# A change to a kernel

A Trainium2 kernel in raw Bass. Each change is traced through the code before it is run; then its result is given, and at the end why.

## The inputs

From the reference program:

~~~python
kernel_name = 'mk_conv_preact_d4_conv_nchw64_r2_9d4c15'
~~~

The reference program's inputs, by name, type and shape:

~~~text
x: float32 [2, 32, 64, 64]
L0_conv_conv_w: float32 [32, 32, 3, 3]
L0_conv_off_w: float32 [18, 32, 3, 3]
L0_conv_off_b: float32 [18]
L0_conv_mask_w: float32 [9, 32, 3, 3]
L0_conv_mask_b: float32 [9]
L0_conv_gamma: float32 [32]
L0_conv_beta: float32 [32]
L1_conv_weight: float32 [32, 32, 1, 1]
L1_conv_alpha_x: float32 []
L1_conv_alpha_w: float32 []
L2_conv_offset_w: float32 [18, 32, 3, 3]
L2_conv_offset_b: float32 [18]
L2_conv_deform_w: float32 [32, 32, 3, 3]
L2_conv_deform_b: float32 [32]
L3_conv_w1: float32 [32, 32]
L3_conv_b1: float32 [32]
L3_conv_w2: float32 [32, 32]
L3_conv_b2: float32 [32]
L3_conv_w3: float32 [32, 32]
L3_conv_b3: float32 [32]
~~~

## The kernel

This version passes the check below. Parts that the changes do not touch are left out, as marked.

~~~python
import concourse.bass as bass
from concourse import mybir
from contextlib import ExitStack
F32 = mybir.dt.float32
BF16 = mybir.dt.bfloat16
I32 = mybir.dt.int32
U32 = mybir.dt.uint32
ALU = mybir.AluOpType
ACT = mybir.ActivationFunctionType
AXIS_X = mybir.AxisListType.X
B, C, H, W = 2, 32, 64, 64
N = H * W
TAPS = 9
P = 128
TILES = N // P
GRID = H + 1
PITCH = W + 2
QPIX = -(-GRID * PITCH // P) * P
QTILES = QPIX // P
BLK = 512
NBLK = N // BLK
CORNERS = 4
# ... lines 23 to 30 left out
SLOTS = 4
# ... lines 32 to 38 left out
DENSE_TILES = 11
GATHERED = (TILES - DENSE_TILES, TILES)
FIRST_OF = (0, GATHERED[0])
STEPS = DENSE * TAPS
TILE_AT = {n: i for i, n in enumerate(n for n in range(1, STEPS - 1) if n not in (5, 7, 14, 21))}
PAIRS = TILES // 2
KEY_QUADS = TILES // 4
FIRST_MERGED = 4
MERGED = (PAIRS - FIRST_MERGED) // 2
MAXIMA = 32
# ... lines 49 to 52 left out
FIRST_FILLS = 16
FILLS_BESIDE = [[0, 1, 2], [3, 4, 5], [6, 7, 8], [9, 10], [11, 12], [13, 14], [15], []]
# ... lines 55 to 60 stand in the diff
    ctx = ExitStack()
    with ctx:
        def sb(name, shape, dt=F32):
            return ctx.enter_context(nc.sbuf_tensor(name, shape, dt))
        def sem(name):
            return ctx.enter_context(nc.semaphore(name))
# ... lines 67 to 72 left out
        x_of = [xs[C * b:C * b + C, :] for b in range(B)]
# ... lines 74 to 76 left out
        at = 2 * TAPS * CHUNK
# ... lines 78 to 90 left out
        scratch = sb("scratch", [P, 4096])
        work = sb("probs_and_weighted", [P, 4 * BLK + CORNERS * TAPS * C])
        keys = [work[:, KEY_QUADS * P * b:KEY_QUADS * P * (b + 1)] for b in range(B)]
        weighted = work[:, 4 * BLK:4 * BLK + CORNERS * TAPS * C]
        tile_data = sb("tile_data", [P, SLOTS * TAPS * CORNERS * C + B * TILES * TAPS * CORNERS])
        gathered = tile_data[:, 0:SLOTS * TAPS * CORNERS * C].rearrange("p (u n) -> p u n", u=SLOTS)
        corner_w = tile_data[:, SLOTS * TAPS * CORNERS * C:].rearrange("p (t k) -> p t k", t=B * TILES)
        q_rep = (y_all[:, 0:N], arena[:, 0:N])
# ... lines 99 to 105 stand in the diff
        conv_stats = sb("conv_stats", [B * C, NBLK, 6])
        row_w = tile_data[:, SLOTS * TAPS * CORNERS * C:]
        row_dist = tile_data[:, 0:B * TILES * TAPS * ROWS4].rearrange("p (n j) -> p n j", j=ROWS4)
        first_row = work[:, 0:TILES * TAPS].rearrange("p (t k) -> p t k", t=TILES)
        in_rows = work[:, TILES * TAPS:(B + 1) * TILES * TAPS]
        in_rows_off = work[:, (B + 1) * TILES * TAPS:(2 * B + 1) * TILES * TAPS]
# ... lines 112 to 121 left out
        ones = sb("ones", [P, P])
# ... lines 123 to 143 left out
        psum = ctx.enter_context(nc.psum_tensor("psum", [P, 8, BLK], F32))
# ... lines 145 to 155 left out
        pos, floor_i, floor_f, above = ([y_all[:, N * b + k * CO:N * b + (k + 1) * CO] for b in range(B)] for k in range(4))
        floor_i = [f.bitcast(I32) for f in floor_i]
# ... lines 158 to 163 stand in the diff
        band_int = band_int.bitcast(I32)
        chunk = 3 * BLK
        band_x, band_id = ([y_all[:, (2 * u + k) * chunk:(2 * u + k + 1) * chunk].rearrange("p (t n) -> p t n", t=3)
                            for u in range(2)] for k in range(2))
        conv_parts = scratch[0:3 * C, 2 * chunk:2 * chunk + BLK]
        band_sel = scratch[:, 0:2 * chunk].rearrange("p (u j n) -> p u j n", u=2, j=BAND_PAIRS)
        band_prod = work[:, 0:chunk].rearrange("p (m n) -> p m n", m=ROW_SETS)
# ... lines 171 to 175 left out
        f3 = [flat_quads[:, at:at + values].rearrange("p (t c) -> p t c", t=TILES)
              for at in (0, B * QPIX - values)]
        probs = flat_quads[:, values:values + 2 * 4 * BLK].rearrange("p (u n) -> p u n", u=2)
# ... lines 179 to 215 left out
        parts_added = sem("conv_parts_added"); dense_read = sem("dense_read")
        gathers = [sem(f"gathers_{u}") for u in range(SLOTS)]
        tile_steps = sem("tile_steps"); samples = sem("samples_ready"); turned = sem("samples_turned")
        vals_and_weights = sem("vals_and_weights_ready"); first_weights = sem("first_weights_taken"); outs = sem("outs_done"); outs_read = sem("outs_read")
# ... lines 220 to 223 left out
        g3_ready = sem("g3_ready"); filled = sem("bank_filled"); high_taken = sem("high_taken"); fill_read = sem("fill_read")
        weights_spread = sem("weights_spread"); rest_cols = sem("rest_columns"); q_ready = sem("q_ready")
# ... lines 226 to 232 stand in the diff
                            if (dy == 1 or sy == 0) and (dx == 1 or sx == 0)]) for sy in range(2) for sx in range(2)]
        N_CONST = 16 * (9 * DEFORMS + 11)
        NM_STEPS, SUM_STEPS = 5, 6
        def lin(n, scale=1, off=0):
            var, step, start = n
            if isinstance(var, int):
                return (var * step + start) * scale + off
            return var * (step * scale) + (start * scale + off)
        def wait(eng, semaphore, value):
            if not isinstance(value, int) or value > 0:
                eng.wait_ge(semaphore, value)
        NORM_0, NORM_BN, NORM_1, NORM_2, NORM_3 = 0, 1, 2, 3, 4
        BOTH = slice(0, B * C)
        IMAGE = [slice(C * b, C * b + C) for b in range(B)]
# ... lines 247 to 263 left out
        def fill_kind(n):
            if n < NBLK:
                return "k", n
            if n == NBLK or n > NBLK + 6:
                return "q", max(0, n - NBLK - 6)
# ... lines 269 to 275 stand in the diff
            return FILLS_BESIDE[t], range(c, c + SCORED_BESIDE[t])
        FILL_AT = [(NBLK - 2, d) for d in range(1, KEY_QUADS)] + [(NBLK - 1, d) for d in range(KEY_QUADS)]
        PARTS_BANK, ADDED_BANK, TURNED_BANK = 3, 4, 4
        def mix_bank(b, ky):
            return 3 * b + ky
        TURN_BANK = (6, 7)
# ... lines 282 to 301 left out
        def taken(b, fills):
            var, stp, start = fills
# ... lines 304 to 308 left out
        def fill_ahead(b, j):
            var, stp, start = j
            return (var, stp, start + FIRST_FILLS + FILLS * b)
        def before(b, j):
# ... lines 313 to 318 stand in the diff
            return MERGED_SCORED if tiles else SCORED
        @block.sync
        def _(sp):
            for h in range(2):
                for b in range(B):
                    here = slice(N // 2 * h, N // 2 * (h + 1))
                    sp.dma_start(x_of[b][:, here], x[b].rearrange("c h w -> c (h w)")[:, here]).then_inc(x_loaded[h], 16)
# ... lines 326 to 338 left out
            for b in range(B):
                sp.dma_start(col[IMAGE[b], 2:3], conv2_b).then_inc(consts_loaded, 16)
# ... lines 341 to 395 left out
            for b in range(B):
                sp.wait_ge(x_final, NBLK * (b + 1))
                sp.dma_start(out[b].rearrange("c h w -> c (h w)"), x_of[b]).then_inc(out_stored, 16)
            sp.wait_ge(out_stored, 16 * B)
        @block.gpsimd
        def _(pool):
            steps = [0]
            def const(ins, ready=None):
# ... lines 404 to 406 left out
                if ready is not None:
                    pool.sem_inc(ready, 1)
# ... lines 409 to 470 left out
            def far_table():
# ... lines 472 to 474 left out
                stored, part_of = 0, QPIX * CORNERS * C // P // 4
# ... lines 476 to 493 left out
            for d in range(DEFORMS):
# ... lines 495 to 512 left out
                for b in range(B):
# ... lines 514 to 518 left out
                    with pool.Fori(1 if b == 0 else 0, GATHERED[b] // SLOTS) as i:
                        for u in range(SLOTS):
                            slot = (FIRST_OF[b] + u) % SLOTS
                            await_samples((i, SLOTS, FIRST_OF[b] + u - SLOTS))
                            gather(quad_table[1][b], gathered[:, slot, :], slot, gathers[slot])
# ... lines 524 to 529 stand in the diff
            def step(ins):
                count[0] += 1
                ins.then_inc(dve, 1)
                v.wait_ge(dve, count[0])
            def normalise(n, rows, known, gammas=None):
                v.bn_aggr(mv[rows, n, 0:2], known).then_inc(var_ready, 1)
                v.wait_ge(dev_ready, n + 1)
                if gammas is None:
                    step(v.reciprocal(norm[rows, n, 0:1], mv[rows, n, 2:3]))
                    v.scalar_tensor_tensor(norm[rows, n, 1:2], mv[rows, n, 0:1], -1.0, norm[rows, n, 0:1],
                                           ALU.mult, ALU.mult).then_inc(norm_ready, 1)
                else:
# ... lines 542 to 545 left out
                    v.tensor_tensor(norm[rows, n, 1:2], norm[rows, n, 1:2], gammas[1], ALU.add).then_inc(norm_ready, 1)
# ... lines 547 to 574 left out
            def indices(b):
# ... lines 576 to 587 left out
                v.scalar_tensor_tensor(index_f[:, mine, :], ff[:, :, :, 0], float(PITCH), ff[:, :, :, 1],
                                       ALU.mult, ALU.add).then_inc(indexed, 1)
# ... lines 590 to 698 left out
            def far_pair(n):
# ... lines 700 to 705 left out
                for b in range(B):
                    v.wait_ge(rows_mixed, lin(n, 3, 3))
                    wait(v, halved[b] if b else l0_samples[b], lin(n))
                    at = lin(n, 1, TILES * b)
                    v.tensor_tensor(
# ... lines 711 to 713 left out
                        [:, :, :, None].to_broadcast([P, TAPS, CORNERS, C]), ALU.mult).then_inc(weighed[b], 3)
# ... lines 715 to 717 left out
            def l0_group_stats(g):
                var, stp, start = g
# ... lines 720 to 740 left out
            def corner_products(n, weights, corners_of):
                wait(v, samples, lin(n))
                v.tensor_tensor(
# ... lines 744 to 746 left out
                    [:, :, :, None].to_broadcast([P, TAPS, CORNERS, C]), ALU.mult).then_inc(tile_steps, 1)
            def corner_sums(n, u):
                v.wait_ge(tile_steps, lin(n, 2, 1))
                half = 2 * TAPS * C
# ... lines 751 to 753 left out
                wait(v, turned, lin(n, 1, -1))
                v.tensor_tensor(sampled[:, u, :], weighted[:, 0:half // 2], weighted[:, half // 2:half], ALU.add)\
                    .then_inc(samples, 1)
            def weight_corners(b, pair, u, copied=True):
                var, stp, start = pair
# ... lines 759 to 762 left out
                if copied:
                    wait(v, vals_and_weights, lin(tile_no(b, pair, u)))
# ... lines 765 to 768 left out
            def finish(b, pair, u):
                v.wait_ge(outs, lin(tile_no(b, pair, u), 1, 1))
                var, stp, start = pair
                at = lin((var, 2 * stp, 2 * start + u), P)
                here = slice(at, at + P) if isinstance(at, int) else bass.ds(at, P)
                v.scalar_tensor_tensor(x_of[b][:, here], psum[IMAGE[b], SAMPLES, 0:P], col[IMAGE[b], 2:3], x_of[b][:, here],
                                       ALU.add, ALU.add).then_inc(outs_read, 1)
            def finished_block_stats(b, j):
                var, stp, start = j
                v.wait_ge(outs_read, lin(j, 4, FIRST_OF[b] + 4))
# ... lines 779 to 781 left out
            def place_bands():
# ... lines 783 to 794 left out
                band_step(v.tensor_scalar(band_no, band_no, 0.5, 1.0 / SPAN, ALU.add, ALU.mult))
                band_step(v.tensor_copy(band_int, band_no))
                band_step(v.tensor_copy(over, band_int))
                band_step(v.tensor_tensor(band_no, over, band_no, ALU.is_gt))
# ... lines 799 to 805 stand in the diff
            def select_bands(n):
                v.wait_ge(band_hat_x, n + 1)
# ... lines 808 to 816 left out
            def weigh_bands(n, m):
# ... lines 818 to 822 left out
                v.tensor_tensor(band_prod[:, m, 0:w], psum[:, m, 0:w], hat_y[n % 2][:, m, 0:w], ALU.mult).then_inc(band_prods, 1)
            def finish_dense(i):
                v.wait_ge(parts_added, i + 1)
                j = NBLK - DENSE + i
                w = width(TAPS * i)
                here = slice(BLK * j + BLK - w, BLK * j + BLK)
                v.scalar_tensor_tensor(x_of[0][:, here], psum[0:C, ADDED_BANK, 0:w], col[0:C, 2:3], x_of[0][:, here],
                                       ALU.add, ALU.add).then_inc(dense_read, 1)
# ... lines 831 to 834 left out
                v.bn_stats(kept[:, 6 * j:6 * j + 6], x_of[0][:, here]).then_inc(finished_stat, 1)
            def dense_and_tiles():
                v.wait_ge(first_weights, 1)
                select_bands(0)
                before = None
                for n in range(STEPS):
# ... lines 841 to 855 left out
                    if before is not None:
# ... lines 857 to 859 left out
                        if before == GATHERED[0] - 1:
                            v.wait_ge(outs_read, GATHERED[0])
                            v.wait_ge(dense_read, 1)
                            j, kept = before // 4, stats[IMAGE[0], :, :].rearrange("p j k -> p (j k)")
                            v.bn_stats(kept[:, 6 * j:6 * j + 6], x_of[0][:, BLK * j:BLK * j + BLK]).then_inc(finished_stat, 1)
# ... lines 865 to 869 left out
                    before = tile
                finish_dense(DENSE - 1)
            def add_relu():
                for q in range(4):
                    here = slice(N // 4 * q, N // 4 * (q + 1))
                    v.wait_ge(bn_out, q + 1)
                    v.tensor_tensor(xs[:, here], xs[:, here], ys[:, here], ALU.add).then_inc(relu_added, 1)
# ... lines 877 to 892 left out
            def l1_sign_ste(b):
                v.wait_ge(l1_tanh, b + 1)
                step(v.tensor_tensor(l1_sign_q[:, b, :], l1_sign_q[:, b, :], l1_tanh_q[:, b, :], ALU.subtract))
                v.tensor_tensor(l1_sign_q[:, b, :], l1_sign_q[:, b, :], l1_tanh_q[:, b, :], ALU.add).then_inc(l1_signs, 1)
# ... lines 897 to 902 left out
            def l3_variance():
                v.wait_ge(finished_stat, NBLK)
                v.bn_aggr(mv[IMAGE[0], NORM_3, 0:2], stats[IMAGE[0], 0:NBLK, :]).then_inc(var_ready, 1)
            def l3_normed():
# ... lines 907 to 909 left out
                v.scalar_tensor_tensor(norm[rows, n, 1:2], mv[rows, n, 0:1], -1.0, norm[rows, n, 0:1],
                                       ALU.mult, ALU.mult).then_inc(norm_ready, 1)
# ... lines 912 to 915 left out
            def read_fill(b, n, block=None):
# ... lines 917 to 920 left out
                here = slice(lo, lo + BLK) if isinstance(lo, int) else bass.ds(lo, BLK)
                fills = n if isinstance(n, tuple) else (0, 0, n + FILLS * b)
                bank = psum[:, fill_bank(b, n), :]
                if kind in "qk":
# ... lines 925 to 929 left out
                    v.scalar_tensor_tensor(dst, dst, keep_rest[:, c:c + 1], bank, ALU.mult, ALU.add).then_inc(fill_read, 1)
# ... lines 931 to 940 left out
            def prepare_image_1(j, s):
# ... lines 942 to 946 left out
                if (j, s) == (NBLK - 2, 1):
# ... lines 948 to 950 left out
                    v.scalar_tensor_tensor(norm[rows, n, 1:2], mv[rows, n, 0:1], -1.0, norm[rows, n, 0:1],
                                           ALU.mult, ALU.mult).then_inc(norm_ready, 1)
# ... lines 953 to 957 left out
            def queries(b, j, off=0):
                var, stp, start = j
                return (var, stp, start + NBLK * b + off)
            def largest(b, j, chunks):
                for c in chunks:
                    v.wait_ge(chunk_scored, lin(queries(b, j), MAXIMA, c + 1))
                    v.reduce_max(maxes[:, c // NBLK, c % NBLK:c % NBLK + 1], psum[:, FREE + c % 2, :], AXIS_X)\
                        .then_inc(maxed, 1)
            def negated(b, j):
                q = queries(b, j)
                v.wait_ge(maxed, lin(q, MAXIMA, MAXIMA))
                wait(v, nm_mm, lin(q))
# ... lines 970 to 982 left out
            def sum_part(b, j, k):
                q = queries(b, j)
                total, inverse, quotient = att_sum[:, 0, :], att_sum[0:C, 1, :], att_sum[IMAGE[b], 2, :]
                if k == 0:
                    v.wait_ge(sums_copied, lin(q, 1, 1))
                    v.tensor_tensor(total, att_halves[:, 0, :], att_halves[:, 1, :], ALU.add).then_inc(sum_steps, 1)
                    v.wait_ge(sum_steps, lin(q, SUM_STEPS, 1))
                elif k <= 4:
                    part_of = slice(P * (k - 1), P * k)
                    v.reciprocal(inverse[:, part_of], att_sum[C:2 * C, 0, part_of]).then_inc(sum_steps, 1)
                elif k == 5:
                    v.wait_ge(sum_steps, lin(q, SUM_STEPS, 5))
                    v.tensor_tensor(quotient, total[0:C, :], inverse, ALU.mult).then_inc(sum_steps, 1)
                else:
                    v.wait_ge(sum_steps, lin(q, SUM_STEPS, 6))
# ... lines 998 to 1003 stand in the diff
                wait(v, scored, lin(queries(b, j), 2 * KEY_QUADS))
                at = lin(j, BLK)
                here = slice(at, at + BLK) if isinstance(at, int) else bass.ds(at, BLK)
# ... lines 1007 to 1012 stand in the diff
                if last and b == 0:
                    b_next, nxt = 1, (0, 0, 0)
                scored_at = scored_in(b, last, tiles)
                more = sum(scored_at) > 0
                for s in range(KEY_QUADS):
                    if prepare is not None:
                        prepare(s)
                    if tiles and s % 2 == 0 and s:
                        finish(1, *merged_pair(j, s // 2 - 1))
# ... lines 1022 to 1035 stand in the diff
                        finished_block_stats(1, (var, stp, start + FIRST_MERGED // 2))
            def attention(b):
                v.wait_ge(residuals, 1 + 4 * b)
                if b == 0:
                    assert MERGED == NBLK - 2
                    attend(b, (0, 0, 0), first=True, tiles=True, ahead=True)
                    with v.Fori(1, MERGED) as j:
# ... lines 1043 to 1047 left out
                else:
                    read_fill(1, FIRST_FILLS - 1)
                    attend(b, (0, 0, 0), ahead=True)
                    with v.Fori(1, NBLK - 2) as j:
# ... lines 1052 to 1059 stand in the diff
                    v.wait_ge(x_loaded[2 * j // NBLK], 16 * B)
                block_stats(j)
# ... lines 1062 to 1101 left out
            first = (0, 0, 0)
# ... lines 1103 to 1124 left out
        def _(act):
# ... lines 1126 to 1130 left out
            def take_sums():
                for k in range(NBLK):
                    j = 2 * (k % 4) + k // 4
                    act.wait_ge(block_stat, 2 * NBLK + k + 1)
                    act.activation(xs[:, BLK * j:BLK * j + BLK], psum[0:B * C, j, :], ACT.Identity).then_inc(l1_added, 1)
# ... lines 1136 to 1146 left out
            def copy_offsets(b, h):
                act.wait_ge(convs, 2 * b + h + 1)
                act.activation(flat_0[:, b, h, :], psum[:, 2 * b + h, :], ACT.Identity).then_inc(convs_copied, 1)
# ... lines 1150 to 1231 left out
            def hats_of_bands(x, y):
# ... lines 1233 to 1246 left out
                if x < STEPS:
                    act.wait_ge(band_dist_x, x + 1)
                    act.activation(across, across, ACT.Relu, scale=-1.0, bias=ones[:, 0:1]).then_inc(band_hat_x, 1)
                if 0 <= y < STEPS:
                    act.wait_ge(band_dist_y, y + 1)
                    down = hat_y[y % 2][:, :, 0:width(y)]
                    act.activation(down, down, ACT.Relu, scale=-1.0, bias=ones[:, 0:1]).then_inc(band_hat_y, 1)
            def copy_parts(i):
                act.wait_ge(band_convs, TAPS * (i + 1))
                w = width(TAPS * i)
                act.activation(conv_parts[:, 0:w], psum[0:3 * C, PARTS_BANK, 0:w], ACT.Identity).then_inc(parts_copied, 1)
            def dense_and_tiles():
# ... lines 1259 to 1264 left out
                for n in range(STEPS):
                    hats_of_bands(n + 2, n + 1)
                    if TILE_AT.get(n - 1) is not None:
                        before = TILE_AT[n - 1]
# ... lines 1269 to 1272 left out
            def l1_normed():
# ... lines 1274 to 1276 left out
                for q in range(2, 4):
                    act.activation(l1_normed_q[C * q:C * q + C, 1, :], x_of[1][:, N // 4 * q:N // 4 * (q + 1)], ACT.Identity,
                                   scale=norm[IMAGE[1], NORM_1, 0:1], bias=norm[IMAGE[1], NORM_1, 1:2]).then_inc(l1_g_rest, 1)
# ... lines 1280 to 1285 left out
            def take_fill(b, n, block=None):
# ... lines 1287 to 1292 left out
                here = slice(lo, lo + BLK) if isinstance(lo, int) else bass.ds(lo, BLK)
# ... lines 1294 to 1298 left out
                act.activation((qa if kind == "q" else ka)[b][:, here], bank, ACT.Identity).then_inc(high_taken, 1)
            def l3_residual():
                act.wait_ge(g3_ready, 1)
                act.activation(x_of[0], x_of[0], ACT.Identity, scale=one_more[IMAGE[0], :],
                               bias=norm[IMAGE[0], NORM_3, 1:2]).then_inc(residuals, 1)
            def prepare_image_1(j, s):
# ... lines 1305 to 1316 left out
                if j == NBLK - 1 and 3 <= s < 7:
                    quarter = slice(N // 4 * (s - 3), N // 4 * (s - 2))
                    act.wait_ge(g3_ready, 5)
                    act.activation(x_of[1][:, quarter], x_of[1][:, quarter], ACT.Identity, scale=one_more[rows, :],
                                   bias=norm[rows, n, 1:2]).then_inc(residuals, 1)
            def copy_sums(b, j):
                var, stp, start = j
# ... lines 1324 to 1346 stand in the diff
                    if prepare is not None:
                        prepare(s)
                    if tiles and s % 2 == 0:
                        tile(1, *merged_pair(j, s // 2))
            def attention(b):
                if b == 0:
                    act.preload_act_table(ACT.Exp)
                    attend(b, (0, 0, 0), first=True, tiles=True, ahead=True)
                    with act.Fori(1, MERGED) as j:
                        attend(b, (j, 1, 0), tiles=True, ahead=True)
                    for j in range(MERGED, NBLK):
                        attend(b, (0, 0, j), last=j == NBLK - 1, prepare=lambda s, j=j: prepare_image_1(j, s))
                else:
                    take_fill(1, FIRST_FILLS - 1)
                    attend(b, (0, 0, 0), ahead=True)
                    with act.Fori(1, NBLK - 2) as j:
# ... lines 1363 to 1370 stand in the diff
            mask(0)
            act.wait_ge(consts_made, 2)
# ... lines 1373 to 1385 left out
            for q in range(4):
                here = slice(N // 4 * q, N // 4 * (q + 1))
# ... lines 1388 to 1415 left out
        def _(pe):
# ... lines 1417 to 1469 left out
            def turn_0(n, b):
# ... lines 1471 to 1475 left out
                for g in range(3):
                    turned_to, part_of = psum[0:3 * C, TURN_BANK[b], P * g:P * g + P], slice(3 * C * g, 3 * C * g + 3 * C)
# ... lines 1478 to 1518 left out
            def rows(b):
                if b:
                    pe.wait_ge(bands_copied, BAND_PAIRS)
                for g in range(9):
                    wait(pe, rows_copied, 9 * b + g - 3)
# ... lines 1524 to 1527 left out
            def turn(b, pair, u):
                n = tile_no(b, pair, u)
                pe.wait_ge(samples, lin(n, 1, 1))
                wait(pe, outs_read, lin(n))
# ... lines 1532 to 1542 left out
            def turn_bands():
                by_corner = ident[:, :].rearrange("p (q c) -> p q c", q=CORNERS)
                pe.wait_ge(rows_copied, 9)
                for j in range(BAND_PAIRS):
                    for band in (2 * j, 2 * j + 1):
                        part_of = slice(W * (band % 2), W * (band % 2) + W)
# ... lines 1549 to 1574 left out
            def add_parts(i):
                pe.wait_ge(parts_copied, i + 1)
# ... lines 1577 to 1583 stand in the diff
                pe.wait_ge(conv_rep_loaded, 64)
                pe.wait_ge(stack_made, 1)
                before = None
                for n in range(STEPS):
# ... lines 1588 to 1598 left out
                    before = TILE_AT.get(n)
# ... lines 1600 to 1607 left out
            def l1_products(b, k):
# ... lines 1609 to 1613 left out
                for h in range(2):
                    here = slice(BLK * h, BLK * h + BLK)
# ... lines 1616 to 1621 left out
            def fill(b, n, block=None):
                kind, at = ("q", None) if block is not None else fill_kind(n)
                if block is None:
                    block = (0, 0, at)
                fills = n if isinstance(n, tuple) else (0, 0, n + FILLS * b)
                bank = fill_bank(b, n)
                if b or isinstance(n, tuple):
                    pe.wait_ge(fill_read, lin(fills))
                elif n >= 4:
                    pe.wait_ge(fill_read, n - 3)
                if kind in "qk":
                    lo = lin(block, BLK)
                    here = slice(lo, lo + BLK) if isinstance(lo, int) else bass.ds(lo, BLK)
                    last = pe.matmul(psum[:, bank, :], w_rep[:, 0 if kind == "q" else 1, :, :].rearrange("p r c -> p (r c)"),
                                     g2[0:C + 1, here], start=True, stop=True)
                elif kind in "pr":
                    c = C if kind == "p" else 2 * C
                    for r in range(4):
                        last = pe.matmul(psum[C * r:C * r + C, bank, :].rearrange("p (m n) -> p m n", m=4),
                                         w123_sb[:, c:c + C],
                                         g2[0:C + 1, :].rearrange("p (m r n) -> p m r n", r=4, n=P)[:, 4 * at:4 * at + 4, r, :],
                                         start=True, stop=True)
                else:
                    pe.wait_ge(fill_read, FILLS * b + n - 1)
                    for m in range(4):
                        last = pe.transpose(psum[:, bank, P * m:P * m + P], packed_values[:, 4 * at + m, :], ident[:, :])
                last.then_inc(filled, 1)
            def prepare_image_1(j, s):
                if (j, s) in FILL_AT:
                    n = FILL_AT.index((j, s))
                    if n == 0:
                        pe.wait_ge(outs_read, sum(GATHERED))
# ... lines 1654 to 1656 left out
            def score_chunks(b, j, chunks):
                var, stp, start = j
                n = (var, stp * MAXIMA, (start + NBLK * b) * MAXIMA)
                for c in chunks:
                    wait(pe, maxed, lin(n, 1, c - 1))
# ... lines 1662 to 1666 left out
            def turn_maxima(b, j):
                var, stp, start = j
                pe.wait_ge(nm_ready, lin((var, stp, start + NBLK * b), 1, 1))
                for t in range(4):
                    last = pe.matmul(psum[:, FREE, P * t:P * t + P], nm_parts[:, t, :, :].rearrange("p r k -> p (r k)"),
                                     ident_h[:, :], start=True, stop=True)
                last.then_inc(nm_mm, 1)
            def weigh(b, j, s, half):
# ... lines 1675 to 1680 stand in the diff
                                     probs[:, s % 2, BLK * i:BLK * i + BLK], start=s == 0 and half == 0,
# ... lines 1682 to 1689 stand in the diff
                    b_next, nxt = 1, (0, 0, 0)
                scored_at = scored_in(b, last, tiles)
                more = sum(scored_at) > 0
                c = 0
                for s in range(KEY_QUADS):
                    n = (var, KEY_QUADS * stp, KEY_QUADS * (start + NBLK * b) + s)
                    wait(pe, probs_ready, lin(n, 2))
                    if s == 0:
                        pe.wait_ge(q_ready, lin((var, stp, start + NBLK * b), 1, 1))
# ... lines 1699 to 1702 left out
                    if s == 0:
                        pe.wait_ge(nm_rows, lin((var, stp, start + NBLK * b), 1, 1))
# ... lines 1705 to 1710 left out
                    if m and c == 0:
                        if b_next != b:
                            pe.wait_ge(fill_read, FILLS + NBLK + 1)
                        else:
                            pe.wait_ge(fill_read, lin(j, 1, FILLS * b + FIRST_FILLS) if b or tiles else FILLS)
# ... lines 1716 to 1726 stand in the diff
                    for half in range(2):
                        if weighing:
                            weigh(*earlier, half)
                        score_chunks(b_next, nxt, range(cuts[1 + half], cuts[2 + half]))
                    c += m
                    if tiles and s % 2 == 0:
                        turn(1, *merged_pair(j, s // 2))
                    if tiles and s % 2 == 1:
# ... lines 1735 to 1742 stand in the diff
                if b == 0:
                    pe.wait_ge(fill_read, FIRST_FILLS)
                    attend(b, (0, 0, 0), first=True, tiles=True, ahead=True)
                    with pe.Fori(1, MERGED) as j:
                        attend(b, (j, 1, 0), tiles=True, ahead=True)
                    for j in range(MERGED, NBLK):
                        attend(b, (0, 0, j), last=j == NBLK - 1, prepare=lambda s, j=j: prepare_image_1(j, s))
                else:
                    pe.wait_ge(fill_read, FILLS + FIRST_FILLS - 1)
                    fill(1, FIRST_FILLS - 1)
                    attend(b, (0, 0, 0), ahead=True)
                    with pe.Fori(1, NBLK - 2) as j:
                        attend(b, (j, 1, 0), ahead=True)
                    attend(b, (0, 0, NBLK - 2))
# ... lines 1757 to 1762 stand in the diff
            offsets_0(1, 0)
            turn_offsets_0(0)
# ... lines 1765 to 1828 left out
~~~

## The check

Each version is built for the chip and then run in the instruction-level simulator with its race detector on. The run must end, and the outputs must be finite and agree with the reference within bounds. A version can fail by a data race, a semaphore race, a deadlock, NaN or inf, wrong values, a read of memory that it has not written, or a refusal by the build. The simulator fills memory that was never written with NaN and refuses most reads of bytes that still belong to an earlier tile.

## Change 1, to the kernel above

~~~diff
--- before.py
+++ after.py
@@ -55,6 +55,7 @@
 SCORED_BESIDE = [0, 0, 0, 4, 8, 8, 12, 0]
 FILLS = FIRST_FILLS + NBLK - 2
 SCORES, SUMS, FREE, SAMPLES = 0, 4, 5, 7
+TOTALS = SAMPLES
 HATS = 5
 def build(nc, x, off_w, off_b, conv_w, gamma, beta, l1_w, l1_ax, l1_aw, off2_w, off2_b, conv2_w, conv2_b,
           w123, b123, out):
@@ -99,7 +100,7 @@
         qa = (y_all[:, N:N + N // 2].bitcast(BF16), tile_data[:, 0:N // 2].bitcast(BF16))
         ka = (y_all[:, N + N // 2:2 * N].bitcast(BF16), arena[:, N:N + N // 2].bitcast(BF16))
         conv_rep = sb("conv_rep", [P, TAPS, C])
-        stack = sb("stack", [3 * C, C])
+        stack = sb("stack", [4 * C, C])
         band_cols = sb("band_columns", [P, BAND_PAIRS + ROW_SETS])
         reach = sb("reach", [P, B + 2])
         in_reach = sb("in_reach", [1, 1], U32)
@@ -158,6 +159,9 @@
         frac = [y_all[:, N * b + 3 * CO:N * b + 5 * CO].rearrange("p (n w) -> p n w", w=2) for b in range(B)]
         att_sum = scratch[0:2 * C, 0:3 * BLK].rearrange("p (s n) -> p s n", s=3)
         packed_values = scratch[:, 6 * BLK:8 * BLK].rearrange("p (m n) -> p m n", n=P)
+        att_groups = scratch[:, 4 * BLK:6 * BLK].rearrange("p (k n) -> p k n", k=2)
+        pair_sums = work[:, 4 * BLK:6 * BLK]
+        quad_sums = tile_data[:, N // 2:N // 2 + KEY_QUADS * BLK].rearrange("p (s n) -> p s n", s=KEY_QUADS)
         att_halves = scratch[0:2 * C, 4 * BLK:6 * BLK].rearrange("p (h n) -> p h n", h=2)
         band_pos, band_int, band_floor, band_no = (y_all[:, at:at + BLK] for at in (5 * CO, 5 * CO + BLK, N + 5 * CO, N + 5 * CO + BLK))
         band_frac = band_int
@@ -226,7 +230,7 @@
         chunk_scored = sem("chunk_scored"); maxed = sem("maxed"); nm_steps = sem("nm_steps")
         nm_ready = sem("nm_ready"); nm_mm = sem("nm_mm"); nm_rows = sem("nm_rows")
         scored = sem("scores_ready"); probs_ready = sem("probs_ready"); summed = sem("sums_done")
-        sums_copied = sem("sums_copied"); sum_steps = sem("sum_steps"); residuals = sem("residuals_added")
+        sums_copied = sem("sums_copied"); probs_paired = sem("probs_paired"); quads_summed = sem("quads_summed"); totals_made = sem("totals_made"); totals_copied = sem("totals_copied"); stacked = sem("stacked"); stacks_copied = sem("stacks_copied"); quotient_steps = sem("quotient_steps"); sum_steps = sem("sum_steps"); residuals = sem("residuals_added")
         x_final = sem("x_final")
         block = ctx.enter_context(nc.Block())
         SHIFTS = [(sy, sx, [(dy, dx) for dy in range(2) for dx in range(2)
@@ -269,7 +273,7 @@
             return "pprrvv"[n - NBLK - 1], (n - NBLK - 1) % 2
         def fill_bank(b, n):
             if isinstance(n, tuple):
-                return SAMPLES if b else FREE + 1
+                return FREE + 1
             return SAMPLES if b else SCORES + n % 4
         def beside_tile(t):
             c = sum(SCORED_BESIDE[:t])
@@ -313,6 +317,8 @@
             if b and isinstance(j[0], int) and j[2] == 0:
                 return 0, (0, 0, NBLK - 1)
             return b, (j[0], j[1], j[2] - 1)
+        def has_totals(b, j):
+            return b == 1 and not (isinstance(j[0], int) and j[2] == 0)
         def scored_in(b, last, tiles):
             if last:
                 return LAST_SCORED if b == 0 else NONE_SCORED
@@ -524,6 +530,22 @@
                     for n in range(FIRST_OF[b] + GATHERED[b] // SLOTS * SLOTS, FIRST_OF[b] + GATHERED[b]):
                         await_samples((0, 0, n - SLOTS))
                         gather(quad_table[1][b], gathered[:, n % SLOTS, :], n % SLOTS, gathers[n % SLOTS])
+            def sum_probs(j):
+                var, stp, start = j
+                for s in range(KEY_QUADS):
+                    p = (var, KEY_QUADS * stp, KEY_QUADS * start + s)
+                    pool.wait_ge(probs_ready, lin(p, 2, 2 * KEY_QUADS * NBLK + 2))
+                    wait(pool, quads_summed, lin(p))
+                    pool.tensor_tensor(pair_sums, probs[:, s % 2, 0:2 * BLK], probs[:, s % 2, 2 * BLK:4 * BLK], ALU.add)\
+                        .then_inc(probs_paired, 1)
+                    pool.wait_ge(probs_paired, lin(p, 1, 1))
+                    wait(pool, totals_made, lin(j, 2, 0 if s >= 4 else -1))
+                    pool.tensor_tensor(quad_sums[:, s, :], pair_sums[:, 0:BLK], pair_sums[:, BLK:2 * BLK], ALU.add)\
+                        .then_inc(quads_summed, 1)
+            pool.wait_ge(outs_read, sum(GATHERED))
+            sum_probs((0, 0, 0))
+            with pool.Fori(1, NBLK) as j:
+                sum_probs((j, 1, 0))
         @block.vector
         def _(v):
             count, block_count = [0], [0]
@@ -799,7 +821,7 @@
                 band_step(v.tensor_tensor(band_no, over, band_no, ALU.subtract))
                 v.scalar_tensor_tensor(band_frac, band_no, -float(SPAN), band_pos, ALU.mult, ALU.add)\
                     .then_inc(bands_made, 1)
-                for q in range(3):
+                for q in range(4):
                     mine = slice(C * q, C * q + C)
                     last = v.tensor_copy(stack[mine, :], ident[mine, mine])
                 last.then_inc(stack_made, 1)
@@ -998,6 +1020,21 @@
                     at = lin(j, BLK)
                     here = slice(at, at + BLK) if isinstance(at, int) else bass.ds(at, BLK)
                     v.tensor_tensor(x_of[b][:, here], x_of[b][:, here], quotient, ALU.add).then_inc(x_final, 1)
+            def quotient_part(b, j, k):
+                var, stp, start = j
+                total, inverse, quotient = att_sum[:, 0, :], att_sum[0:C, 1, :], att_sum[IMAGE[b], 2, :]
+                if k <= 4:
+                    v.wait_ge(stacks_copied, lin(j, 1, 1))
+                    part_of = slice(P * (k - 1), P * k)
+                    v.reciprocal(inverse[:, part_of], att_sum[C:2 * C, 0, part_of]).then_inc(quotient_steps, 1)
+                elif k == 5:
+                    v.wait_ge(quotient_steps, lin(j, 5, 4))
+                    v.tensor_tensor(quotient, total[0:C, :], inverse, ALU.mult).then_inc(quotient_steps, 1)
+                else:
+                    v.wait_ge(quotient_steps, lin(j, 5, 5))
+                    at = lin(j, BLK)
+                    here = slice(at, at + BLK) if isinstance(at, int) else bass.ds(at, BLK)
+                    v.tensor_tensor(x_of[b][:, here], x_of[b][:, here], quotient, ALU.add).then_inc(x_final, 1)
             def take_queries(b, j):
                 if isinstance(j[0], int) and j[2] == 0:
                     v.wait_ge(fill_read, FILLS * b + NBLK + 1)
@@ -1007,6 +1044,7 @@
                 v.tensor_copy(q_now, q_rep[b][:, here]).then_inc(q_ready, 1)
             def attend(b, j, first=False, last=False, tiles=False, prepare=None, ahead=False):
                 var, stp, start = j
+                totalled = has_totals(b, j)
                 nxt = (var, stp, start + 1)
                 c = 0
                 b_next = b
@@ -1022,14 +1060,16 @@
                     if tiles and s % 2 == 0:
                         weight_corners(1, *merged_pair(j, s // 2))
                         sum_corners(1, *merged_pair(j, s // 2))
+                    for k in {5: (1, 2), 6: (3, 4), 7: (5, 6)}.get(s, ()) if totalled else ():
+                        quotient_part(*before(b, j), k)
                     largest(b_next, nxt, range(c, c + scored_at[s]))
                     c += scored_at[s]
                     if s == KEY_QUADS - 1 and more:
                         take_queries(b_next, nxt)
                         negated(b_next, nxt)
-                    if s and not first:
+                    if s and not first and not totalled:
                         sum_part(*before(b, j), s - 1)
-                    if ahead and s == (3 if b else KEY_QUADS - 1):
+                    if ahead and s == KEY_QUADS - 1:
                         read_fill(b, fill_ahead(b, j), (var, stp, start + 2))
                     if tiles and s == KEY_QUADS - 1:
                         finish(1, *merged_pair(j, 3))
@@ -1052,8 +1092,8 @@
                         attend(b, (j, 1, 0), ahead=True)
                     attend(b, (0, 0, NBLK - 2))
                     attend(b, (0, 0, NBLK - 1), last=True)
-                    for k in range(7):
-                        sum_part(b, (0, 0, NBLK - 1), k)
+                    for k in range(1, 7):
+                        quotient_part(b, (0, 0, NBLK - 1), k)
                     v.wait_ge(x_final, NBLK * B)
             for j in range(NBLK):
                 if j % (NBLK // 2) == 0:
@@ -1324,23 +1364,39 @@
                 act.wait_ge(summed, lin((var, stp, start + NBLK * b), KEY_QUADS, KEY_QUADS))
                 act.activation(att_halves[:, 0, :], psum[0:2 * C, SUMS, :], ACT.Identity)
                 act.activation(att_halves[:, 1, :], psum[2 * C:4 * C, SUMS, :], ACT.Identity).then_inc(sums_copied, 1)
+            def copy_groups(j):
+                var, stp, start = j
+                act.wait_ge(sum_steps, SUM_STEPS * NBLK)
+                act.wait_ge(summed, lin((var, stp, start + NBLK), KEY_QUADS, KEY_QUADS))
+                act.activation(att_groups[:, 0, :], psum[:, SUMS, :], ACT.Identity).then_inc(sums_copied, 1)
+            def copy_totals(j):
+                act.wait_ge(totals_made, lin(j, 2, 2))
+                act.activation(att_groups[:, 1, :], psum[:, TOTALS, :], ACT.Identity).then_inc(totals_copied, 1)
+            def copy_stacks(j):
+                act.wait_ge(stacked, lin(j, 1, 1))
+                act.activation(att_sum[:, 0, :], psum[0:2 * C, TOTALS, :], ACT.Identity).then_inc(stacks_copied, 1)
             def maxima_row(b, j):
                 var, stp, start = j
                 act.wait_ge(nm_mm, lin((var, stp, start + NBLK * b), 1, 1))
                 act.activation(nm_row[:, :], psum[:, FREE, :], ACT.Identity).then_inc(nm_rows, 1)
             def attend(b, j, first=False, last=False, tiles=False, prepare=None, ahead=False):
                 var, stp, start = j
+                totalled = has_totals(b, j)
                 for s in range(KEY_QUADS):
                     n = (var, KEY_QUADS * stp, KEY_QUADS * (start + NBLK * b) + s)
                     wait(act, summed, lin(n, 1, -1))
+                    if b:
+                        wait(act, probs_paired, lin((var, KEY_QUADS * stp, KEY_QUADS * start + s), 1, -1))
                     for h in range(2):
                         act.wait_ge(scored, lin(n, 2, h + 1))
                         act.activation(probs[:, s % 2, 2 * BLK * h:2 * BLK * (h + 1)],
                                        psum[:, SCORES + 2 * h:SCORES + 2 * h + 2, :].rearrange("p a n -> p (a n)"),
                                        ACT.Exp).then_inc(probs_ready, 1)
-                    if s == 0 and not first:
+                    if s == 0 and not first and not totalled:
                         copy_sums(*before(b, j))
-                    if ahead and s == (2 if b else KEY_QUADS - 1):
+                    if totalled and s in (0, 2, 4):
+                        (copy_groups, copy_totals, copy_stacks)[s // 2](before(b, j)[1])
+                    if ahead and s == KEY_QUADS - 1:
                         take_fill(b, fill_ahead(b, j), (var, stp, start + 2))
                     if s == KEY_QUADS - 1 and sum(scored_in(b, last, tiles)) > 0:
                         maxima_row(*((1, (0, 0, 0)) if last else (b, (var, stp, start + 1))))
@@ -1363,8 +1419,8 @@
                         attend(b, (j, 1, 0), ahead=True)
                     for j in range(NBLK - 2, NBLK):
                         attend(b, (0, 0, j), last=j == NBLK - 1)
-                    act.wait_ge(sum_steps, SUM_STEPS * (NBLK * B - 2) + 1)
-                    copy_sums(b, (0, 0, NBLK - 1))
+                    for copy in (copy_groups, copy_totals, copy_stacks):
+                        copy((0, 0, NBLK - 1))
             other_quads(0, lambda: copy_offsets_0(0, 0))
             copy_offsets_0(0, 1)
             copy_offsets_0(1, 0)
@@ -1577,7 +1633,7 @@
                 if i:
                     pe.wait_ge(dense_read, i)
                 w = width(TAPS * i)
-                pe.matmul(psum[0:C, ADDED_BANK, 0:w], stack[:, :], conv_parts[:, 0:w], start=True, stop=True).then_inc(parts_added, 1)
+                pe.matmul(psum[0:C, ADDED_BANK, 0:w], stack[0:3 * C, :], conv_parts[:, 0:w], start=True, stop=True).then_inc(parts_added, 1)
             def dense_and_tiles():
                 pe.wait_ge(bands_copied, BAND_PAIRS)
                 pe.wait_ge(bands_cleared, 1)
@@ -1675,6 +1731,13 @@
                 var, stp, start = j
                 n = (var, KEY_QUADS * stp, KEY_QUADS * (start + NBLK * b) + s)
                 pe.wait_ge(probs_ready, lin(n, 2, half + 1))
+                if b:
+                    for i in range(4) if half else ():
+                        last = pe.matmul(psum[C * i:C * i + C, SUMS, :], f3[b][:, 4 * s + i, 0:C],
+                                         probs[:, s % 2, BLK * i:BLK * i + BLK], start=s == 0, stop=s == KEY_QUADS - 1)
+                    if half:
+                        last.then_inc(summed, 1)
+                    return
                 for h in range(2):
                     i = 2 * half + h
                     last = pe.matmul(psum[2 * C * h:2 * C * h + 2 * C, SUMS, :], f3[b][:, 4 * s + i, :],
@@ -1682,8 +1745,22 @@
                                      stop=s == KEY_QUADS - 1 and half == 1)
                 if half:
                     last.then_inc(summed, 1)
+            def add_totals(j, late):
+                pe.wait_ge(quads_summed, lin(j, KEY_QUADS, 8 if late else 4))
+                for g in range(4):
+                    last = pe.matmul(psum[C * g:C * g + C, TOTALS, :], ones[:, 0:C], quad_sums[:, 4 * late + g, :],
+                                     start=not late, stop=bool(late))
+                last.then_inc(totals_made, 1)
+            def stack_groups(j):
+                var, stp, start = j
+                pe.wait_ge(sums_copied, lin((var, stp, start + NBLK), 1, 1))
+                pe.wait_ge(totals_copied, lin(j, 1, 1))
+                for k in range(2):
+                    last = pe.matmul(psum[C * k:C * k + C, TOTALS, :], stack[:, :], att_groups[:, k, :], start=True, stop=True)
+                last.then_inc(stacked, 1)
             def attend(b, j, first=False, last=False, tiles=False, prepare=None, ahead=False):
                 var, stp, start = j
+                totalled = has_totals(b, j)
                 nxt = (var, stp, start + 1)
                 b_next = b
                 if last and b == 0:
@@ -1716,11 +1793,11 @@
                     earlier = (b, j, s - 1) if s else (*before(b, j), KEY_QUADS - 1)
                     weighing = s > 0 or not first
                     ready = min(m, 2)
-                    half_way = ready if tiles and s % 2 == 0 else max(ready, m // 2 + ready // 2)
+                    half_way = ready if b or tiles and s % 2 == 0 else max(ready, m // 2 + ready // 2)
                     cuts = [c, c + ready, c + half_way, c + m]
                     score_chunks(b_next, nxt, range(cuts[0], cuts[1]))
-                    if ahead and b == 0 and s == KEY_QUADS - 1:
-                        pe.wait_ge(maxed, lin((var, stp, start + 1), MAXIMA, MAXIMA))
+                    if ahead and s == KEY_QUADS - 1:
+                        pe.wait_ge(maxed, lin((var, stp, start + 1 + NBLK * b), MAXIMA, MAXIMA))
                         fill(b, fill_ahead(b, j), (var, stp, start + 2))
                     if s == 1:
                         wait(pe, sums_copied, lin((var, stp, start + NBLK * b)))
@@ -1735,8 +1812,14 @@
                         convolve(1, *merged_pair(j, s // 2))
                     if prepare is not None:
                         prepare(s)
-                    if ahead and b and s == 1:
-                        fill(b, fill_ahead(b, j), (var, stp, start + 2))
+                    if totalled and s == 1:
+                        add_totals(before(b, j)[1], 1)
+                    if totalled and s == 3:
+                        stack_groups(before(b, j)[1])
+                    if b and s == 5:
+                        if totalled:
+                            pe.wait_ge(stacks_copied, lin(j))
+                        add_totals(j, 0)
                     if s == KEY_QUADS - 1 and more:
                         turn_maxima(b_next, nxt)
             def attention(b):
@@ -1757,6 +1840,8 @@
                     attend(b, (0, 0, NBLK - 1), last=True)
                     for half in range(2):
                         weigh(b, (0, 0, NBLK - 1), KEY_QUADS - 1, half)
+                    add_totals((0, 0, NBLK - 1), 1)
+                    stack_groups((0, 0, NBLK - 1))
             first = (0, 0, 0)
             offsets_0(0, 0)
             offsets_0(0, 1)
~~~

### Trace

1. The diff, hunk by hunk.
 - `TOTALS = SAMPLES` (bank 7). `stack` grows to `[4*C, C]`.
 - New views: `att_groups` = scratch 2048:3072, on the bytes of `att_halves`; `pair_sums` = work 2048:3072, on the head of `weighted`; `quad_sums` = tile_data 2048:6144.
 - Eight semaphores are added. `fill_bank` for a tuple n becomes FREE+1 = 6 for both images.
 - `has_totals`: image 1, except its first block.
 - Pool: `sum_probs` for 8 blocks after `outs_read`.
 - Vector: a fourth stack copy; `quotient_part`; the image-1 fill read moves to s = 7.
 - Act: `copy_groups/totals/stacks`, a `probs_paired` wait, the fill take moved to s = 7.
 - PE: `stack[0:3*C]` in `add_parts`, four-column `weigh`, `add_totals`, `stack_groups`, the fill moved.

2. Stack. `range(4)` copies ident[32q:32q+32, same] into partitions 32q, so all 128 rows are written before `stack_made`. `stack[0:3 * C, :]` keeps the 96-row contraction. `stack_groups` contracts 128 rows of `att_groups`. Shapes agree.

3. Sums arithmetic. With f3 `[P, TILES, c]`, `weigh` for b=1 uses columns 0:C, and group i goes to psum partitions 32i. Each group starts at s=0 and stops at s=7, one matmul per s. Different quadrants of one bank have separate zero regions, as the Trainium skill's PSUM page states, so four starts do not clear each other. Totals: `ones[:, 0:C]` against quad_sums row 4*late+g accumulates quads 0..3 in early mode and 4..7 in late mode, partitions 32g, late without start. quad_sums[s] is the sum of the four probs slices over the free axis, and PE sums partitions. `stack_groups` then adds four groups: k=0 gives values to partitions 0:32, k=1 totals to 32:64. `copy_stacks` writes att_sum[0:64, 0]. quotient = total[0:C]*inverse. Correct algebra.

4. Pool wait numbers. `probs_ready` gains 2 per quad: image 0 contributes 2*8*8=128. lin(p,2,2*KEY_QUADS*NBLK+2) = 2p+130, the end of quad p of image 1. Good. `quads_summed >= p` protects pair_sums from the previous read. `probs_paired >= p+1` before the second add. `totals_made` gains 2 per block (early, late): for s<4, wait 2j-1: early of block j-1 done, which read rows 0..3. For s>=4, 2j: late of j-1 done, which read rows 4..7. Right.

5. Who else reads probs and overwrites them? Act at quad n waits `summed >= n-1` and, for b, `probs_paired >= 8j+s-1`, i.e. pool finished pair index 8j+s-2, the same parity. Good. Image 1's first quads (j=0, s=0,1) have no wait on `probs_paired`, correctly.

6. Is pair_sums free? work 2048:3072 was `weighted`, used by corner sums until tile `samples`. Pool waits `outs_read >= sum(GATHERED)`; that follows all finishes, hence all tiles' samples. keys cover work[0:2048] for both images (KEY_QUADS*P*b = 1024 each), ending at 2048. No overlap with pair_sums.

7. Is quad_sums free? tile_data width: 4*9*4*32 = 4608, plus 2*32*36 = 2304, total 6912. `quad_sums` 2048:6144 covers gathered slots and part of `corner_w` (4608:6912). qa[1] is tile_data 0:2048. Gathered and corner_w are consumed before the last `outs_read`. `weight_corners` or Act's `take_weights` reads corner_w for image 1 tiles, before outs_read. Closed by `pool.wait_ge(outs_read, sum(GATHERED))`.

8. Could fp32 ones or quad_sums mismatch in dtype? `sb` defaults to F32; `ones` F32; quad_sums F32. probs is a slice of `flat_quads`, whose dtype is in a left-out line; the matmul with f3 shares that buffer. pair_sums is F32. PE's att_groups and stack are F32. GpSimd touches only SBUF here, so PSUM is no issue.

9. Bank 7. TOTALS shares with SAMPLES and with `fill_bank(1, n)` for integer n, i.e. image-1 fills done beside image 0's last blocks and `fill(1, FIRST_FILLS-1)`. First early add_totals runs at j=0, s=5 of image 1. Fill n=15 is issued before attend. Does its reader finish? At j=0, s=7 the wait is later than s=5. PE waits `quads_summed >= 4` only. Act `take_fill(1, 15)` and vector `read_fill(1, 15)` stand first in their queues. PE at s=5 waits `probs_ready` for quads 0..4, which act produces after take_fill. Vector's `read_fill(1,15)`: PE's scoring waits `maxed` for chunks of the next block, which vector issues after read_fill in order. Does scoring happen by s=5? For m and c==0 the code waits `fill_read >= lin(j,1,FILLS*b+FIRST_FILLS)` = 22+16 = 38 at j=0. read_fill 15 makes fill_read 38. With MAXIMA 32 over 8 quads, scoring likely starts by s=5 (`cuts` with range up to 32; SCORED is unseen), and a total of 32 alternating over two banks with `maxed` waits. So closed if SCORED opens early.

10. Bank 6 for the fill. FREE+c%2 uses banks 5 and 6. At s=7 PE waits `maxed >= 32*(j+1+8)`, i.e. all chunks of block j+1 maxed: lin((var,stp,start+1+NBLK*b),32,32) = 32*(j+10). Queries index j+1+8, first chunk count 32*(j+9), complete at 32*(j+10). So the fill waits for all 32 chunks of the next block, after `score_chunks(cuts[0], cuts[1])` at s=7 only. If SCORED[7] exceeds `ready` there would be a stall; image 0 used the same wait with its own lists under tiles, `MERGED_SCORED`. For b=1 the list is `SCORED`, left out at lines 49 to 52 and so unread.

11. Hence the question: does `SCORED[7]` exceed 2? The old image-1 path put the fill at s=1, so nothing required it small. But image 0's `ahead` blocks all have `tiles=True`, hence `MERGED_SCORED`. The diff does not touch SCORED, and changes `half_way` for b to `ready`, so any m>2 remainder comes after. The list is unseen; the vector side calls `negated` at s=7, and `read_fill` after it, consistent with chunks finishing by s=7.

12. The next chunk after the fill. Block j+2's first chunk into bank 6 comes after `fill_read >= lin(j,1,38)` with j the next: at block j+1, 39+j-... fill n=16+j raises fill_read to 39+j; at block j+1 the wait is 39+j. Good. `turn_maxima` uses bank 5 only, and `fill_bank` is 6. Good.

13. PE fill's wait `fill_read >= 22+16+j`, met by the earlier fill. Act take_fill at s=7 precedes maxima_row; PE fill precedes turn_maxima: same order. Vector at s=7: largest, take_queries, negated, read_fill. `negated` waits `nm_mm >= q`, past. Then PE turn_maxima waits nm_ready from negated. No cycle. `take_queries` reads block j+1 while the fill writes block j+2.

14. Bank 7 order in a middle block j. s=1: late totals of j-1, waits quads 8 of j-1. s=2 act copies. s=3 stack_groups starts on bank 7 after `totals_copied >= j`. s=4 act copies stacks. s=5 waits `stacks_copied >= j`, then early totals. lin(before) with stp kept is right. SUMS: PE at s=1 waits `sums_copied >= j+8`, met by copy_groups at act s=0, which needs `summed`. PE's weigh of (j-1, 7) occurs at s=0 of j. Act at s=0 after exp of quad 0: summed waits 8(j+8), made by PE s=0. PE s=0 needs `probs_ready` of quad 7 of j-1, done first. Fine.

15. Act s=2 waits `totals_made >= 2j`; PE s=1 needs pool quads of j-1 all summed, which needs probs only and totals_made 2(j-1). Pool s=4.. of j-1 waits late of j-2, at PE s=1 of j-1. Act exp for quad 3 of j-1 needs probs_paired. No cycle; PE s=1 needs `probs_ready` of quad 0, before act s=2.

16. att_groups covers partitions 0..127 of scratch 2048:3072; att_halves was read by vector's sum_part k=0 of image 0's last block. `copy_groups` waits `sum_steps >= 48`; sum_part increments 6 per block over 8 blocks: k=0, four reciprocals, k=5 make 6. Image 0's last block finishes at image 1 block 0 (has_totals false there). Act waits at block 1 s=0. Block 0's `copy_sums` uses before = (0, 7), right. Does k=6 land at s=7 of block 0? Yes, before block 1. att_groups[:,1] versus packed_values (3072:) is disjoint. copy_groups overwriting att_groups[0] needs the prior stack_groups read finished: act already waited on `stacked` for the previous block.

17. att_sum[:,0] rewritten by copy_stacks of block j-1 at s=4 of j, while quotient k=1..5 of j-2 ran on vector at s=5..7 of j-1. What orders them? Act at s=4 has waited `scored` for block j, whose PE chunks needed... PE scores of j wait `nm_rows`, and PE s=0 waits `q_ready` for j, issued at vector s=7 of j-1 after `quotient_part` 5 and 6 in the code (quotient precedes `take_queries`). Quotient 6 waits `quotient_steps >= 5`, so k=5's read is complete before then. Act transitively follows. For the first, image 0's sum_part: k=5, 6 at s=6, 7 of block 0 stand after take_queries, but act waits `sum_steps >= 48`, which covers k=5; k=6 reads quotient only, at IMAGE[0] partitions, rather than total. quotient for b=1 is att_sum[32:64, 2]; different partitions. The next `inverse` write is after vector's own waits. quotient rewrite by k=5 of the next block follows k=5's wait on `quotient_steps` for reciprocals that vector issues after k=6's read.

18. `quotient_steps`: 5 per block. k=5 waits 5j+4, k=6 waits 5j+5. Good. x_final for image 1 counts 1 per block. `total[0:C]*inverse` writes IMAGE[1] partitions from inputs at partition 0, all in SBUF quadrant 0, as `sum_part` shapes it.

19. Tail: act waits, PE weighs block 7 s=7, `add_totals(7, 1)` waits quads 64; copy_groups wait summed 128. stack_groups. Vector k 1..6. The probs of the last quad are summed by pool. Good. The early totals at block 7, s=5 happen through `if b and s == 5`.

20. Pool placement: `sum_probs` follows the gathers; the Fori covers 1..7 and waits as expressions. Does `pair_sums` on Pool reading two inputs hazard across cores? Elementwise, same partitions, and waits exist. In block 0, `wait(pool, totals_made, -1 / 0)` is skipped.

21. Weighing: every new access traced has a wait, the riskiest being bank 7's early totals against the last integer fill and samples, closed by `fill_read >= 38` before scoring and the vector queue order. What remains open is the unseen `SCORED` list against the `maxed` wait at s=7. The forecast is a pass.

Verdict before the run: it passes the check (chance of passing: 72 in 100).

### Result

The version failed with a data race.

~~~text
RaceCondition: Single-core race (core 0)
WRITE(scratch) without proper synchronization with prior op READ(scratch) which is DVE instruction #1661, but this WRITE is only synchronized with DVE instructions through #1660.
Prior Instruction I-4293 : DVE Reciprocal wait:S[stacks_copied]>=7 out=[dt.float32@scratch_set+512:[[4096, 32], [1, 128]]] in=[dt.float32@scratch_set+131072:[[4096, 32], [1, 128]]]  update:S[quotient_steps]++1
Current Instruction I-5943 : ACT Activation wait:S[stacked]>=8 out=[dt.float32@scratch_set:[[4096, 64], [1, 512]]] in=[dt.float32@psum_set+3584:[[4096, 64], [1, 512]], 0, 1, 0] func=ActivationFunctionType.Identity  update:S[stacks_copied]++1
~~~

## Trying a fix

The ACT write is the tail's `copy_stacks((0, 0, NBLK - 1))`, which waits `stacked` >= 8 and rewrites `att_sum[:, 0, :]`. The DVE Reciprocal waits `stacks_copied` >= 7, so it is k=1 of block 6, reading `att_sum[C:2 * C, 0, part_of]`. In earlier blocks `take_queries` follows the quotient parts and `q_ready` carries their order to ACT through PE. Block 7 has `last=True`, takes no queries, and its scores were ordered before block 6's quotient. Replacing `sum_steps` in the tail with three bare copies left nothing ordering them after it; step 17 argued only for copies inside `attend`. A repair must make ACT wait for block 6's four reciprocals and its k=5 product, five counts per block, 35 in all. Only the tail lacks this order, so the wait belongs there.

~~~diff
--- before.py
+++ after.py
@@ -1420,4 +1420,5 @@
                     for j in range(NBLK - 2, NBLK):
                         attend(b, (0, 0, j), last=j == NBLK - 1)
+                    act.wait_ge(quotient_steps, 5 * (NBLK - 1))
                     for copy in (copy_groups, copy_totals, copy_stacks):
                         copy((0, 0, NBLK - 1))
~~~

Count 35 includes every read of slot 0 by block 6's quotient, and k=6 reads only slot 2. Vector reaches 35 inside block 7 after `stacks_copied` 7, which ACT supplies at s=4, so no cycle appears. Increments 36 to 39 wait for `stacks_copied` 8, after this wait, so they do not race. `att_groups` is already protected by `stacked` 7. What remains is a hidden fault in the final drain or in values, which seems unlikely. Chance of passing: 88 in 100.

The patched version passed the check.

The run confirms that the wait removes the reported race, and the check found no second fault; the patched version was not run on a chip. The try says of block 7 that "its scores were ordered before block 6's quotient"; that is shown only for the quads that ACT takes up to s = 4, before it supplies `stacks_copied` 7. The later scores are not ordered before the quotient. What matters is that no printed wait of theirs orders them after it. That block 7 takes no queries rests on `NONE_SCORED`, whose values stand in left-out lines; the race message agrees with it. It cures the fault, but orders more than needed: `copy_groups` and `copy_totals` write only `att_groups`, which Vector does not read in image 1's quotient, yet both now wait, giving up their overlap with block 6's quotient. The wait could stand directly before the tail `copy_stacks`, or inside that function.

## Why change 1 failed

The deciding rule is that a buffer read by one engine and rewritten by another needs a semaphore chain from the last read to the write; the Trainium skill's architecture page calls unsynced access a real hazard. Before the change, Vector itself wrote `total`, so its own queue and `sum_steps` kept that write behind the reads. Whether a chip would give wrong values depends on timing: Vector likely runs well ahead. Not run.

The trace in hindsight. Step 17 asked the right question but answered it only for the middle blocks and the first, not for the last: "Act at s=4 has waited `scored` for block j" and "Act transitively follows". Step 19 then passed the tail by listing "quads 64" and "summed 128", without asking what orders the tail `copy_stacks` after the quotient of block 6.

The printed code showed it. `take_queries` stands under `more`, with `last=True` choosing `NONE_SCORED`, and the three tail copies have no wait on `quotient_steps`. The change also removes `act.wait_ge(sum_steps, SUM_STEPS * (NBLK * B - 2) + 1)`, a tail wait on Vector. That wait ordered less than is needed here: its count, 85, was reached by the old k = 0 sum of block 6, whose read of `att_halves` it guarded, and so before that block's reciprocals.

Step 21 named bank 7 as riskiest; the fault was in `scratch`. Its "every new access traced has a wait" is false for the tail `copy_stacks`, whose wait on `stacked` does not cover block 6's reads. Step 10 first writes `32*(j+1+8)`, then correctly 32*(j+10). Its "stall" would be a hang, since the remaining chunks stand behind the wait on PE. Two slips did no harm: step 1 counts eight new semaphores where the diff adds seven, and step 17 puts `sum_part` k = 5 after `take_queries`, though at s = 6 it stands before it and only k = 6 comes after.

To carry over. When a buffer's reuse is ordered only through the next loop block's handshake, trace the copy made after the last block separately, and check what each removed tail wait ordered.
